# A change to a kernel

A Trainium2 kernel in raw Bass. Each change is traced through the code before it is run; then its result is given, and at the end why.

## The inputs

From the reference program:

~~~python
kernel_name = 'mk_decoder_postln_d1_seqx_r2_1c31dc'
~~~

The reference program's inputs, by name, type and shape:

~~~text
x: float32 [8, 512, 512]
ctx_1024: float32 [8, 512, 512]
L0_attn_qn_w: float32 [512]
L0_attn_qn_b: float32 [512]
L0_attn_q_w: float32 [512, 512]
L0_attn_q_b: float32 [512]
L0_attn_kvn_w: float32 [512]
L0_attn_kvn_b: float32 [512]
L0_attn_kv_w: float32 [512, 1024]
L0_attn_kv_b: float32 [1024]
L0_attn_out_w: float32 [512, 512]
L0_attn_out_b: float32 [512]
L0_attn_ln_w: float32 [32]
L0_attn_ln_b: float32 [32]
L0_attn_rh_w: float32 [512, 1]
L0_attn_rh_b: float32 [1]
L0_xattn_Wq: float32 [512, 512]
L0_xattn_Wk: float32 [512, 512]
L0_xattn_Wv: float32 [512, 512]
L0_ffn_cn_w1: float32 [512, 512]
L0_ffn_cn_b1: float32 [512]
L0_ffn_cn_w2: float32 [512, 256]
L0_ffn_cn_b2: float32 [256]
L0_ffn_cn_w3: float32 [256, 128]
L0_ffn_cn_b3: float32 [128]
L0_ffn_cn_w4: float32 [128, 1]
L0_ffn_cn_b4: float32 [1]
L0_ffn_gc_w1: float32 [512, 256]
L0_ffn_gc_b1: float32 [256]
L0_ffn_gc_w2: float32 [256, 128]
L0_ffn_gc_b2: float32 [128]
L0_ffn_gc_w3: float32 [128, 1]
L0_ffn_gc_b3: float32 [1]
L0_ffn_adaptive_range: float32 [1]
~~~

## The kernel

This version passes the check below. Parts that the changes do not touch are left out, as marked.

~~~python
from contextlib import ExitStack
import numpy as np
import concourse.bass as bass
from concourse import mybir
F32 = mybir.dt.float32
F32R = mybir.dt.float32r
ACT = mybir.ActivationFunctionType
ALU = mybir.AluOpType
AX_X = mybir.AxisListType.X
P = 128
B, S, D = 8, 512, 512
T = S // P
K = D // P
H, HD = 16, 32
# ... lines 15 to 17 left out
EPS = 1e-5
# ... lines 19 to 21 left out
PROJECT_DONE = (4, 8, 9, 10, 12, 14, 15, 16, 16, 16, 16, 16, 16, 16, 16, 16)
# ... lines 23 to 33 left out
ROW = 3 * HD
# ... lines 35 to 45 left out
    def next(self):
        self.n += 1
        return self.base + self.n
# ... lines 49 to 59 left out
        def sem(name):
            return ctx.enter_context(nc.semaphore("r_" + name))
# ... lines 62 to 65 left out
            self.xn = sb("xn", [P, 2, T, D])
# ... lines 67 to 78 left out
        self.x_in, self.c_in = [sem("x_in0"), sem("x_in1")], sem("c_in")
# ... lines 80 to 86 left out
        at = slice(half * K // 2, (half + 1) * K // 2)
# ... lines 88 to 90 left out
def attention_phase(nc, x, x1, w, ctx_in, w_next, ret):
    ctx = ExitStack()
    with ctx:
        def sb(name, shape, dt=F32):
            return ctx.enter_context(nc.sbuf_tensor("a_" + name, shape, dt))
        def sem(name):
            return ctx.enter_context(nc.semaphore("a_" + name))
# ... lines 98 to 121 left out
        minus_half = sb("minus_half", [P, T * HG])
# ... lines 123 to 138 left out
        with nc.sbuf_tensor("a_raw_q", [P, K, G, GQ], F32) as raw_q:
# ... lines 140 to 156 left out
        x_in, xvar_done, xrstd_done = sem("x_in"), sem("xvar_done"), sem("xrstd_done")
# ... lines 158 to 160 left out
        turned, mean_done, centred, squared = sem("turned"), sem("mean_done"), sem("centred"), sem("squared")
# ... lines 162 to 170 left out
        dve_step, pool_step = sem("dve_step"), sem("pool_step")
# ... lines 172 to 185 left out
        def run(unit):
# ... lines 187 to 190 left out
        def _(sp):
            def regroup(U, par):
# ... lines 193 to 195 left out
                for h in range(HG):
                    src = slice(h * HD, (h + 1) * HD)
# ... lines 198 to 200 left out
            def regroup_side(U, par, s):
                c = SIDES[s]
                sp.wait_ge(nTlo_done, 2 * U + s + 1)
                for h in range(HG):
                    src = slice(h * HD, (h + 1) * HD)
# ... lines 206 to 247 left out
        def _(pool):
# ... lines 249 to 259 left out
            def rotate(U, s):
# ... lines 261 to 279 left out
                nc.gpsimd.tensor_tensor(nv[:, :, :, HD // 2:HD], a0, a1, ALU.add).then_inc(turned, 1)
            def wide(a):
                return a.unsqueeze(2).broadcast_to((P, T * HG, HD))
            def centre(U, s):
                c = SIDES[s]
                pool.wait_ge(mean_done, 2 * U + s + 1)
                nc.gpsimd.tensor_tensor(n[:, c], n[:, c], wide(mean[:, c]), ALU.subtract).then_inc(centred, 1)
            def head_norm(U, s):
                c = SIDES[s]
                pool.wait_ge(var_done, 2 * U + s + 1)
                nc.gpsimd.tensor_tensor(rstd[:, c], rstd[:, c], minus_half[:, :], ALU.pow).then_inc(pool_step, 1)
# ... lines 291 to 300 left out
            def add_bias(b, t):
                pool.wait_ge(y_in, 16 * (b + 1))
                nc.gpsimd.tensor_tensor(y[:, t, :], y[:, t, :], out_bias[:, :], ALU.add).then_inc(y_biased, 1)
# ... lines 304 to 340 left out
            nc.gpsimd.tensor_tensor(ret.rstd[:, :], ret.rstd[:, :], minus_half[:, 0:T], ALU.pow).then_inc(ret.xrstd_done, 1)
        @block.vector
        def _(dve):
# ... lines 344 to 351 left out
            def x_stats(b, t):
                if t == 0:
                    dve.wait_ge(x_in, 16 * (b + 1))
# ... lines 355 to 358 left out
            def x_moments(b):
# ... lines 360 to 365 left out
                nc.vector.tensor_scalar(rstd_x[:, :], moments[:, :, 1], 1.0, EPS, ALU.mult, ALU.add).then_inc(xvar_done, 1)
            def x_radius():
                nc.vector.tensor_scalar(per_step[:, :], per_step[:, :], rh_b[:, 0:1], 0.01, ALU.add, ALU.mult).then_inc(dve_step, 1)
# ... lines 369 to 375 left out
                nc.vector.tensor_scalar(eps_next[:, :], per_step[:, :], EPS, None, ALU.mult).then_inc(dve_step, 1)
# ... lines 377 to 384 left out
            def z_low(b, t):
                at = slice(t * P, (t + 1) * P)
                dve.wait_ge(zhi_done, T * b + t + 1)
                nc.vector.tensor_tensor(zT_lo[:, :, at], bank_exp[t % 2][:, :].rearrange("p (k n) -> p k n", k=K),
                                        zT_hi[:, :, at].bitcast(F32), ALU.subtract).then_inc(zlo_done, 1)
            def save_qkv(U, g, t, bank):
                dve.wait_ge(qkv_done, T * U + t + 1)
                if t == 0:
                    if counts(U):
                        dve.wait_ge(turned, 2 * U)
                nc.vector.tensor_tensor(qk[:, t].rearrange("p h i -> p (h i)"), bank[:, 0:2 * GQ],
                                        qkv_bias[:, g, 0:2 * GQ], ALU.add)
                nc.vector.tensor_tensor(v[:, g, t, :], bank[:, 2 * GQ:3 * GQ],
                                        qkv_bias[:, g, 2 * GQ:3 * GQ], ALU.add).then_inc(qkv_saved, 1)
            def head_mean(U, s):
                c = SIDES[s]
                dve.wait_ge(turned, 2 * U + s + 1)
                nc.vector.tensor_reduce(mean[:, c], n[:, c], AX_X, ALU.add).then_inc(dve_step, 1)
                dve.wait_ge(dve_step, steps.next())
                nc.vector.tensor_scalar(mean[:, c], mean[:, c], 1.0 / HD, None, ALU.mult).then_inc(mean_done, 1)
            def head_var(U, s, first_of_batch):
# ... lines 406 to 410 left out
                nc.vector.tensor_reduce(rstd[:, c], turn[:, c, :].rearrange("p (n i) -> p n i", i=HD), AX_X, ALU.add).then_inc(dve_step, 1)
                dve.wait_ge(dve_step, steps.next())
                var = rstd[:, c].rearrange("p (t h) -> p t h", t=T)
                nc.vector.scalar_tensor_tensor(var, var, 1.0 / HD, eps_now[:, :].unsqueeze(2).broadcast_to((P, T, HG)),
                                               ALU.mult, ALU.add).then_inc(var_done, 1)
            def turn_low(U, s, bank):
                c = SIDES[s]
                dve.wait_ge(nThi_done, 2 * U + s + 1)
                nc.vector.tensor_tensor(nT_lo[:, c, :], bank[:, :], nT_hi[:, c, :].bitcast(F32),
                                        ALU.subtract).then_inc(nTlo_done, 1)
# ... lines 421 to 446 left out
            def attn_low(W, g):
                dve.wait_ge(attn_high, W + 1)
                nc.vector.tensor_tensor(attnT_lo[:, g, :], bank_o[:, :], attnT_hi[:, g, :].bitcast(F32),
                                        ALU.subtract).then_inc(attnT_done, 1)
            def add_out(b, t, bank):
                dve.wait_ge(y_biased, T * b + t + 1)
                dve.wait_ge(out_done, T * b + t + 1)
                nc.vector.tensor_tensor(y[:, t, :], bank[:, :], y[:, t, :],
                                        ALU.add).then_inc(y_sum, 1)
            def next_lower(m, half):
                raw, hi, lo = ret.split_part(m, half)
                dve.wait_ge(ret.w_high, SPLITS.index((m, half)) + 1)
                nc.vector.tensor_tensor(lo, raw, hi.bitcast(F32), ALU.subtract).then_inc(ret.w_low, 1)
            def next_stats():
                dve.wait_ge(ret.x_in[0], 16)
# ... lines 462 to 469 left out
                nc.vector.tensor_scalar(ret.rstd[:, :], ret.moments[:, :, 1], 1.0, EPS, ALU.mult, ALU.add).then_inc(ret.xvar_done, 1)
            def next_norm():
                dve.wait_ge(ret.xrstd_done, 1)
                for t in range(T):
                    nc.vector.tensor_scalar(ret.xn[:, 0, t, :], ret.xn[:, 0, t, :], ret.moments[:, t, 0:1], ret.rstd[:, t:t + 1],
                                            ALU.subtract, ALU.mult).then_inc(ret.x_done, 1)
# ... lines 476 to 532 left out
            def rotate(U, s):
# ... lines 534 to 545 left out
                nc.vector.tensor_tensor(nv[:, :, :, 0:HD // 2], a0, a1, ALU.subtract).then_inc(dve_step, 1)
# ... lines 547 to 550 left out
                nc.vector.tensor_tensor(nv[:, :, :, HD // 2:HD], a0, a1, ALU.add).then_inc(turned, 1)
            dve.wait_ge(x_in, 16)
# ... lines 553 to 595 left out
            nc.vector.tensor_tensor(wo_lo[:, :, :], raw_out, wo_hi[:, :, :].bitcast(F32), ALU.subtract).then_inc(out_low, 1)
# ... lines 597 to 623 left out
        def _(act):
            def x_norm(b, t):
# ... lines 626 to 628 left out
                nc.scalar.activation(z[:, t, :], z[:, t, :], ACT.Identity, bias=shift_x[:, t:t + 1],
                                     scale=rstd_x[:, t:t + 1]).then_inc(z_done, 1)
            def z_high(b, t):
# ... lines 632 to 635 left out
                nc.scalar.activation(zT_hi[:, :, at], bank_exp[t % 2][:, :].rearrange("p (k n) -> p k n", k=K),
                                     ACT.Copy).then_inc(zhi_done, 1)
# ... lines 638 to 641 left out
            def turn_high(U, s, bank):
# ... lines 643 to 647 left out
                nc.scalar.activation(nT_hi[:, c, :], bank[:, :], ACT.Copy).then_inc(nThi_done, 1)
            def sum_exps(U, par, i):
# ... lines 650 to 653 left out
                nc.scalar.activation(bank_max[i % NB][:, :], bank_max[i % NB][:, :], ACT.Exp,
                                     bias=neg_max[:, t, ROW + h:ROW + h + 1],
                                     accum_out=sums[:, par, t, h:h + 1]).then_inc(summed, 1)
            def save_inverse(U):
# ... lines 658 to 660 left out
                nc.scalar.activation(inverse[:, :], bank_t[0][:, :], ACT.Copy).then_inc(inverse_saved, 1)
            def save_max(U, par):
                act.wait_ge(maxrow_done, U + 1)
                for h in range(2):
                    nc.scalar.activation(stack[ROW:ROW + HG, par, h, :], bank_max[1][ROW:ROW + HG, :],
                                         ACT.Copy).then_inc(maxrow_saved, 1)
# ... lines 667 to 672 left out
            def attn_hi(W, g):
# ... lines 674 to 676 left out
                nc.scalar.activation(attnT_hi[:, g, :], bank_o[:, :], ACT.Copy).then_inc(attn_high, 1)
            def next_higher(m, half):
                raw, hi, lo = ret.split_part(m, half)
                act.wait_ge(ret.load_w, 16 * 3)
                nc.scalar.activation(hi, raw, ACT.Copy).then_inc(ret.w_high, 1)
# ... lines 682 to 707 left out
            def w_higher(k, c, g0, g1):
                raw = raw_q[:, k, g0:g1] if c == 0 else raw_kv[:, k, c - 1, g0:g1]
                return nc.scalar.activation(w_hi[:, k, g0:g1, c * GQ:(c + 1) * GQ], raw, ACT.Copy,
                                            scale=norm_wb[:, min(c, 1), k:k + 1])
# ... lines 712 to 725 left out
            nc.scalar.activation(wo_hi[:, :, :], raw_out, ACT.Copy).then_inc(out_high, 1)
# ... lines 727 to 741 left out
        def _(pe):
# ... lines 743 to 815 left out
            def project_item(b, g, m):
                U = G * b + g
                t, k = divmod(m, K)
                one = 1 if g == 0 else 2
                if k == 0:
# ... lines 821 to 829 left out
                    else:
                        pe.wait_ge(qkv_saved, T * (U + 3) + t + 1 - one)
# ... lines 832 to 859 left out
            def unit(b, g, left, more):
                U = G * b + g
                for i in range(T * HG):
# ... lines 863 to 865 left out
                    items = list(within(PROJECT_DONE, i)) if left >= 3 else []
# ... lines 867 to 909 left out
            def bias_products(g0, g1):
                for c in range(3):
                    for k in range(K):
                        src = raw_q[:, k, g0:g1] if c == 0 else raw_kv[:, k, c - 1, g0:g1]
# ... lines 914 to 950 left out
            pe.wait_ge(attnT_done, G * B)
# ... lines 952 to 974 left out
class Coupling:
    def __init__(self, nc, ctx):
        def sem(name):
            return ctx.enter_context(nc.semaphore("f_" + name))
# ... lines 979 to 997 left out
        self.x_in, self.split_low, self.last_out = sem("x_in"), sem("split_low"), sem("last_out")
# ... lines 999 to 1007 left out
def retention_phase(nc, x1, ctx_in, x2, w, ret, w_next, cou):
    with ExitStack() as ctx:
        def sb(name, shape, dt=F32):
            return ctx.enter_context(nc.sbuf_tensor("r_" + name, shape, dt))
        def sem(name):
            return ctx.enter_context(nc.semaphore("r_" + name))
        sb("room", [P, (ROOM_W + ROOM_Z + ROOM_STACK) // 4])
        part, xn, cn, stats, moments, rstd = ret.part, ret.xn, ret.cn, ret.stats, ret.moments, ret.rstd
# ... lines 1016 to 1018 left out
        minus_half = sb("minus_half", [P, T])
# ... lines 1020 to 1025 left out
        ystats, ymoments = sb("ystats", [P, T, 6]), sb("ymoments", [P, 2, T, 2])
        yrstd, yshift = sb("yrstd", [P, 2, T]), sb("yshift", [P, 2, T])
# ... lines 1028 to 1034 left out
        x_in, c_in = ret.x_in, ret.c_in
# ... lines 1036 to 1041 left out
        y_done, y_sum, x2_out = sem("y_done"), sem("y_sum"), [sem("x2_out0"), sem("x2_out1")]
        ystats_done, ymoments_done, yvar_done = sem("ystats_done"), sem("ymoments_done"), sem("yvar_done")
        yrstd_done, yshift_done, y_normed = sem("yrstd_done"), sem("yshift_done"), sem("y_normed")
        dve_step, pool_step = sem("dve_step"), sem("pool_step")
# ... lines 1046 to 1048 left out
        def a_batch(do, b, par, nxt=True):
            ages = {"now": (b, par), "next": (b + 1, 1 - par) if nxt else None}
# ... lines 1051 to 1053 left out
        def run(do, tables=lambda: None):
# ... lines 1055 to 1064 left out
        def _(sp):
            def load_in(b, par, pairs):
                if counts(32 * pairs):
                    sp.wait_ge(x2_out[par], 32 * pairs)
                sp.dma_start(xn[:, par], rows(x1, b)).then_inc(x_in[par], 16)
# ... lines 1070 to 1072 left out
            def store(b, par):
                out = rows(x2, b)
                for half in range(2):
                    at = slice(2 * half, 2 * half + 2)
                    sp.wait_ge(y_normed, T * b + 2 * half + 2)
                    sp.dma_start(out[:, at], xn[:, par, at]).then_inc(cou.last_out if b == B - 1 else x2_out[par], 16)
            for dst, src in loads:
                sp.dma_start(dst, src).then_inc(load, 16)
# ... lines 1081 to 1083 left out
            sp.wait_ge(v_done, T * B)
            sp.dma_start(cou.raw1, w_next["cn_w1"].rearrange("(k p) n -> p k n", p=P)).then_inc(cou.load_first, 16)
            sp.dma_start(cou.xn[:, :, :], rows(x2, 0)).then_inc(cou.x_in, 16)
# ... lines 1087 to 1089 left out
            for dst, src in loads_w:
                sp.dma_start(dst, src).then_inc(cou.load, 16)
# ... lines 1092 to 1096 left out
            for dst, src in loads_small:
                sp.dma_start(dst, src).then_inc(cou.load_small, 16)
            store(B - 1, 1)
            sp.wait_ge(cou.load_small, 16 * len(loads_small))
            for par in range(2):
                sp.wait_ge(x2_out[par], 32 * (B // 2 - par))
        @block.gpsimd
        def _(pool):
# ... lines 1105 to 1109 left out
            nc.gpsimd.memset(minus_half[:, :], -0.5).then_inc(pool_step, 1)
            pool.wait_ge(pool_step, steps.next())
            def x_rstd(b, par, _):
                pool.wait_ge(xvar_done, b + 1)
                nc.gpsimd.tensor_tensor(rstd[:, :], rstd[:, :], minus_half[:, :], ALU.pow).then_inc(xrstd_done, 1)
            def rotate(b, par, j):
# ... lines 1116 to 1118 left out
                nc.gpsimd.tensor_tensor(a[:, 2], a[:, 2], a[:, 3], ALU.add).then_inc(turned_kq, 1)
            def out_rstd(b, par, half):
                at = slice(2 * half, 2 * half + 2)
                pool.wait_ge(yvar_done, 2 * b + half + 1)
                nc.gpsimd.tensor_tensor(yrstd[:, par, at], yrstd[:, par, at], minus_half[:, 0:2], ALU.pow).then_inc(yrstd_done, 1)
                pool.wait_ge(yrstd_done, 2 * b + half + 1)
                nc.gpsimd.tensor_tensor(yshift[:, par, at], yshift[:, par, at], yrstd[:, par, at], ALU.mult).then_inc(yshift_done, 1)
# ... lines 1126 to 1130 left out
        def _(dve):
            steps = Steps()
            def x_stats(b, par, _):
                dve.wait_ge(x_in[par], 8 * (b - par) + 16)
# ... lines 1135 to 1142 left out
                nc.vector.tensor_scalar(rstd[:, :], moments[:, :, 1], 1.0, EPS, ALU.mult, ALU.add).then_inc(xvar_done, 1)
            def normalise_x(b, par, half):
                dve.wait_ge(xrstd_done, b + 1)
                for t in (2 * half, 2 * half + 1):
                    nc.vector.tensor_scalar(xn[:, par, t, :], xn[:, par, t, :], moments[:, t, 0:1], rstd[:, t:t + 1],
                                            ALU.subtract, ALU.mult).then_inc(x_done, 1)
            def turned(b, par, arg):
# ... lines 1150 to 1152 left out
                nc.vector.tensor_tensor(inT_lo[:, m, :, at], bank_in[m][t][:, :].rearrange("p (k n) -> p k n", k=K),
                                        inT_hi[:, m, :, at].bitcast(F32), ALU.subtract).then_inc(t_lo, 1)
# ... lines 1155 to 1173 left out
            def v_low(b, par, t):
                dve.wait_ge(v_hi_done, T * b + t + 1)
                nc.vector.tensor_tensor(v_lo[:, t, :], bank_t[t % 2][:, :], v_hi[:, t, :].bitcast(F32),
                                        ALU.subtract).then_inc(v_lo_done, 1)
# ... lines 1178 to 1186 left out
            def scores_low(b, par, mt):
                n = S - mt * P
                dve.wait_ge(s_hi_done, T * b + mt + 1)
                nc.vector.tensor_tensor(s_lo[:, mt, S - n:S], part[:, mt % 2, 0, 0:n],
                                        s_hi[:, mt, S - n:S].bitcast(F32), ALU.subtract).then_inc(s_lo_done, 1)
            def add_out(b, par, t):
                dve.wait_ge(y_done, T * b + t + 1)
                nc.vector.tensor_tensor(xn[:, par, t, :], bank_s[t % 2][:, :], xn[:, par, t, :], ALU.add).then_inc(y_sum, 1)
                dve.wait_ge(y_sum, T * b + t + 1)
                nc.vector.bn_stats(ystats[:, t, :], xn[:, par, t, :]).then_inc(ystats_done, 1)
            def out_moments(b, par, half):
# ... lines 1198 to 1204 left out
                nc.vector.tensor_scalar(yrstd[:, par, at], ymoments[:, par, at, 1], 1.0, EPS, ALU.mult, ALU.add).then_inc(yvar_done, 1)
            def next_lower(b, par, i):
                raw, sign, hi, lo = cou.splits()[i]
                dve.wait_ge(cou.split_high, i + 1)
                nc.vector.scalar_tensor_tensor(lo, raw, sign, hi.bitcast(F32), ALU.mult, ALU.subtract).then_inc(cou.split_low, 1)
            do = {"x_stats": x_stats, "x_norm": normalise_x, "turned": turned, "rotate": multiply, "kq_out": kq_low,
                  "v_out": v_low, "mask": mask_scores, "s_out": scores_low, "add": add_out,
                  "moments": out_moments, "c_split": next_lower}
            run(do, lambda: dve.wait_ge(load, 16 * len(loads)))
        @block.scalar
        def _(act):
            def turned(b, par, arg):
# ... lines 1217 to 1224 left out
                nc.scalar.activation(inT_hi[:, m, :, at], bank_in[m][t][:, :].rearrange("p (k n) -> p k n", k=K),
                                     ACT.Copy).then_inc(t_hi, 1)
# ... lines 1227 to 1234 left out
            def v_high(b, par, t):
                act.wait_ge(v_done, T * b + t + 1)
                if counts(b):
                    act.wait_ge(y_done, T * b)
                nc.scalar.activation(v_hi[:, t, :], bank_t[t % 2][:, :], ACT.Copy).then_inc(v_hi_done, 1)
            def scores_high(b, par, mt):
                n = S - mt * P
                act.wait_ge(s_masked, T * b + mt + 1)
                nc.scalar.activation(s_hi[:, mt, S - n:S], part[:, mt % 2, 0, 0:n], ACT.Copy).then_inc(s_hi_done, 1)
            def normalise_out(b, par, half):
                act.wait_ge(yshift_done, 2 * b + half + 1)
                for t in (2 * half, 2 * half + 1):
                    nc.scalar.activation(xn[:, par, t, :], xn[:, par, t, :], ACT.Identity, bias=yshift[:, par, t:t + 1],
                                         scale=yrstd[:, par, t:t + 1]).then_inc(y_normed, 1)
            def next_higher(b, par, i):
                raw, sign, hi, lo = cou.splits()[i]
                act.wait_ge(cou.load_first, 16)
                nc.scalar.activation(hi, raw, ACT.Copy, scale=sign).then_inc(cou.split_high, 1)
# ... lines 1253 to 1255 left out
        def _(pe):
# ... lines 1257 to 1261 left out
            def turn(b, par, arg):
# ... lines 1263 to 1275 left out
                src = xn[:, par, t] if m == 0 else cn[:, t]
# ... lines 1277 to 1279 left out
            def project_pair(b, par, j):
                m, half = divmod(j, 2)
                src = 1 - m
# ... lines 1283 to 1315 left out
            def weigh(b, par, t):
                at = slice(t * P, (t + 1) * P)
# ... lines 1318 to 1327 left out
                last.then_inc(y_done, 1)
            pe.wait_ge(const_done, 1)
            pe.wait_ge(ret.w_low, len(SPLITS))
            run({"pair": project_pair, "v": project_v, "turn": turn, "scores": scores, "weigh": weigh})
CYCLES = 3
STAGES = [
    ("first", "new", 0), ("l3", "run", 0), ("scale", "old", 0), ("first_out", "new", 0), ("l3_out", "run", 0),
    ("factors", "old", 0), ("first_low", "new", 0), ("first", "new", (1, 0)), ("z", "run", 0), ("first", "new", (1, 1)),
    ("couple", "run", 0), ("first", "new", 2), ("first_out", "new", 1), ("first", "new", 3),
    ("mul", "run", (1, 0)), ("mul", "run", (1, 1)), ("mix", "run", (1, 0)), ("mix", "run", (1, 1)),
    ("mul", "run", (1, 2)), ("mix", "run", (1, 2)), ("mixed", "run", (1, 0)), ("l2", "run", (1, 0)),
    ("mul", "run", (1, 3)), ("mix", "run", (1, 3)), ("mixed", "run", (1, 1)), ("l2", "run", (1, 1)),
    ("mixed", "run", (1, 2)), ("l2", "run", (1, 2)), ("mixed", "run", (1, 3)), ("l2", "run", (1, 3)),
    ("y_scale", "old", 0), ("y_scale", "old", 1), ("first_low", "new", 1), ("y", "old", 0), ("y", "old", 1), ("first_out", "new", 2), ("second", "new", 0),
    ("l2_out", "run", 1), ("y_scale", "old", 2), ("y_scale", "old", 3), ("first_out", "new", 3), ("second_out", "new", 0), ("first_low", "new", 2),
    ("l3", "run", 1), ("twist", "run", 0), ("l3_out", "run", 1), ("second", "new", 1),
    ("twist", "run", 1), ("first_low", "new", 3), ("second_out", "new", 1), ("z", "run", 1), ("gate", "new", 0),
    ("couple", "run", 1),
    ("second", "new", 2), ("gate", "new", 1), ("second", "new", 3),
    ("mul", "run", (2, 0)), ("mul", "run", (2, 1)), ("mix", "run", (2, 0)), ("mix", "run", (2, 1)),
    ("mul", "run", (2, 2)), ("mix", "run", (2, 2)), ("mixed", "run", (2, 0)), ("l2", "run", (2, 0)),
    ("mul", "run", (2, 3)), ("mix", "run", (2, 3)), ("mixed", "run", (2, 1)),
    ("l2", "run", (2, 1)), ("second_out", "new", 2), ("mixed", "run", (2, 2)), ("l2", "run", (2, 2)),
    ("mixed", "run", (2, 3)), ("l2", "run", (2, 3)), ("sums", "run", 0), ("second_out", "new", 3),
    ("y", "old", 2),
# ... lines 1353 to 1361 stand in the diff
            return ctx.enter_context(nc.sbuf_tensor("f_" + name, shape, dt))
        def sem(name):
            return ctx.enter_context(nc.semaphore("f_" + name))
        xT_hi, xT_lo = sb("xT_hi", [P, 2, K, S], F32R), sb("xT_lo", [P, 2, K, S], F32R)
        tw = sb("tw", [P, 2, K, S])
        sb("room", [P, (ROOM_Z + ROOM_STACK) // 4])
        xf, xn, xw, gw1, gw2, gw3 = cou.xf, cou.xn, cou.xw, cou.gw1, cou.gw2, cou.gw3
        w1_hi, w1_lo, w2_hi, w2_lo = cou.w1_hi, cou.w1_lo, cou.w2_hi, cou.w2_lo
        w3_hi, w3_lo, w4_hi, w4_lo = cou.w3_hi, cou.w3_lo, cou.w4_hi, cou.w4_lo
        biases, derived = cou.biases, cou.derived
        ident = sb("ident", [P, P])
        minus_half = sb("minus_half", [P, T])
# ... lines 1374 to 1384 left out
        scale, turned_rows, crossed = sb("scale", [P, 3, T]), sb("turned_rows", [P, 3, T]), sb("crossed", [P, 2, T])
        y = sb("y", [P, T, D])
        ystats, ymoments = sb("ystats", [P, T, 6]), sb("ymoments", [P, T, 2])
        yrstd, yshift = sb("yrstd", [P, T]), sb("yshift", [P, T])
# ... lines 1389 to 1392 left out
        const_done, x_in, xf_in = sem("const_done"), cou.x_in, sem("xf_in")
        twisted = sem("twisted")
        t_done, t_hi, t_lo = sem("t_done"), sem("t_hi"), sem("t_lo")
        first_done, first_hi, first_lo, first_saved = sem("first_done"), sem("first_hi"), sem("first_lo"), sem("first_saved")
        second_done, second_saved = sem("second_done"), sem("second_saved")
        mixed_done, mix_hi, mix_lo = sem("mixed_done"), sem("mix_hi"), sem("mix_lo")
        l2_done, l2_hi, l2_lo = sem("l2_done"), sem("l2_hi"), sem("l2_lo")
        l3_done, l3_hi, l3_lo = sem("l3_done"), sem("l3_hi"), sem("l3_lo")
        z_done, tanh_done, coupled = sem("z_done"), sem("tanh_done"), sem("coupled")
        mean_done, g_done, g_act, base_done = sem("mean_done"), sem("g_done"), sem("g_act"), sem("base_done")
        scale_t, scale_done, y_scaled, yvar_done = sem("scale_t"), sem("scale_done"), sem("y_scaled"), sem("yvar_done")
        yrstd_done, yshift_done, y_done, y_out = sem("yrstd_done"), sem("yshift_done"), sem("y_done"), sem("y_out")
# ... lines 1405 to 1412 stand in the diff
            for name, _, arg in STAGES:
                if name in ("transpose", "turned") and name in do:
                    do[name](0, 0, arg)
            if "split" in do:
                for i in range(K, 9):
# ... lines 1418 to 1424 stand in the diff
                sp.wait_ge(t_done, T * b)
                if b == B - 1:
                    sp.wait_ge(cou.last_out, 32)
                sp.dma_start(xn[:, :, :], rows(x2, b)).then_inc(x_in, 16)
            def load_xf(b):
                if counts(b):
                    sp.wait_ge(yvar_done, b)
                else:
                    sp.wait_ge(cou.split_low, 9)
                sp.dma_start(xf[:, :, :], rows(x2, b)).then_inc(xf_in, 16)
            def store_y(b):
                sp.wait_ge(y_done, T * b + T)
# ... lines 1437 to 1450 stand in the diff
            nc.gpsimd.memset(ident[:, :], 0.0).then_inc(pool_step, 1)
            pool.wait_ge(pool_step, steps.next())
            nc.gpsimd.affine_select(out=ident[:, :], in_=ident[:, :], compare_op=ALU.not_equal, fill=1.0,
                                    base=0, pattern=[[-1, P]], channel_multiplier=1).then_inc(const_done, 1)
# ... lines 1455 to 1460 stand in the diff
        @block.vector
        def _(dve):
            steps = Steps()
            def lower(lo, a, hi):
                return nc.vector.tensor_tensor(lo, a, hi.bitcast(F32), ALU.subtract)
            def moments_of(stats, moments, var, done):
                step = steps.next()
                dve.wait_ge(dve_step, step)
                for t in range(T):
                    last = nc.vector.bn_aggr(moments[:, t, :], stats[:, t, :])
                last.then_inc(dve_step, 1)
                dve.wait_ge(dve_step, steps.next())
                nc.vector.tensor_scalar(var[:, :], moments[:, :, 1], 1.0, EPS, ALU.mult, ALU.add).then_inc(done, 1)
            def turned(b, par, t):
                at = slice(t * P, (t + 1) * P)
# ... lines 1476 to 1481 left out
                nc.vector.tensor_reduce(sums[:, t, :], bank, AX_X, ALU.add)
                lower(xT_lo[:, par, :, at], bank, xT_hi[:, par, :, at]).then_inc(t_lo, 1)
                if t == T - 1:
# ... lines 1485 to 1487 left out
                    nc.vector.tensor_reduce(mean[:, :], sums[:, :, :].rearrange("p t k -> p k t"), AX_X, ALU.add).then_inc(dve_step, 1)
# ... lines 1489 to 1493 left out
            def split(i):
                raw, sign, hi, lo = cou.splits()[i]
                dve.wait_ge(cou.split_high, i + 1)
                nc.vector.scalar_tensor_tensor(lo, raw, sign, hi.bitcast(F32), ALU.mult, ALU.subtract).then_inc(cou.split_low, 1)
            def gate(b, par, step):
                if step == 2:
                    dve.wait_ge(g_act, 3 * b + 3)
                    nc.vector.tensor_scalar(base[:, par:par + 1], gtanh[:, :], derived[:, 3:4], 0.1, ALU.mult, ALU.add).then_inc(base_done, 1)
            multiplied = {}
            def mul(b, par, arg):
# ... lines 1504 to 1515 left out
            def mix(b, par, arg):
# ... lines 1517 to 1524 left out
                nc.vector.tensor_tensor(mixed[:, j, :], at, term[:, j % 2, :], ALU.add).then_inc(mixed_done, 1)
            def twist(b, par, half):
# ... lines 1527 to 1533 left out
                for j in (2 * half, 2 * half + 1):
                    dve.wait_ge(dve_step, multiplied[j])
                    nc.vector.tensor_tensor(tw[:, par, j, :], tw[:, par, j, :], term[:, j % 2, :], ALU.subtract).then_inc(twisted, 1)
# ... lines 1537 to 1547 left out
            def couple(b, par, c):
                dve.wait_ge(tanh_done, CYCLES * b + c + 1)
                if c == 0:
                    dve.wait_ge(base_done, b + 1)
                    nc.vector.tensor_scalar(beta[:, :], coupling[:, :], derived[:, 2:3], base[:, par:par + 1],
                                            ALU.mult, ALU.add).then_inc(coupled, 1)
                    return
                nc.vector.tensor_scalar(coupling[:, :], coupling[:, :], derived[:, 2:3], base[:, par:par + 1], ALU.mult, ALU.add).then_inc(dve_step, 1)
                dve.wait_ge(dve_step, steps.next())
            def add_couplings(b, par, _):
# ... lines 1558 to 1561 left out
                nc.vector.tensor_scalar(alpha[:, :], product, -1.0, 1.0, ALU.mult, ALU.add)
                nc.vector.tensor_tensor(beta[:, :], beta[:, :], coupling[:, :], ALU.add).then_inc(coupled, 1)
# ... lines 1564 to 1567 left out
            def final_factors(b, par, _):
                dve.wait_ge(scale_done, b + 1)
                third, first, second = (turned_rows[:, i, :] for i in range(3))
                nc.vector.tensor_scalar(third, third, derived[:, 2:3], base[:, par:par + 1], ALU.mult, ALU.add).then_inc(dve_step, 1)
                dve.wait_ge(dve_step, steps.next())
                if counts(b):
                    dve.wait_ge(y_scaled, T * b)
                nc.vector.tensor_tensor(crossed[:, 0, :], third, second, ALU.mult)
                nc.vector.tensor_tensor(crossed[:, 1, :], third, first, ALU.mult).then_inc(dve_step, 1)
                dve.wait_ge(dve_step, steps.next())
                nc.vector.scalar_tensor_tensor(scale[:, 0, :], crossed[:, 0, :], -1.0, first, ALU.mult, ALU.add).then_inc(dve_step, 1)
                nc.vector.tensor_tensor(scale[:, 1, :], second, crossed[:, 1, :], ALU.add)
                nc.vector.scalar_tensor_tensor(scale[:, 2, :], second, -1.0, crossed[:, 1, :], ALU.mult, ALU.subtract)
# ... lines 1581 to 1587 stand in the diff
                    last = nc.vector.scalar_tensor_tensor(y[:, t, at], xf[:, t, src * P:(src + 1) * P],
                                                          scale[:, sign, t:t + 1], y[:, t, at], ALU.mult, ALU.add)
                last.then_inc(dve_step, 1)
                dve.wait_ge(dve_step, steps.next())
                last = nc.vector.bn_stats(ystats[:, t, :], y[:, t, :])
                if t == T - 1:
# ... lines 1594 to 1599 stand in the diff
                     "mul": mul, "mix": mix, "mixed": mixed_out, "twist": twist, "l2_out": l2_out, "l3_out": l3_out,
                     "couple": couple, "sums": add_couplings, "scale": take_scale, "factors": final_factors, "y": add_twist,
                     "y_shift": shift_y})
        @block.scalar
        def _(act):
            def turned(b, par, t):
                at = slice(t * P, (t + 1) * P)
                act.wait_ge(t_done, T * b + t + 1)
                if counts(K * (b - 1)):
                    act.wait_ge(second_done, K * (b - 1))
                nc.scalar.activation(xT_hi[:, par, :, at], bank_w[t % 3][:, :].rearrange("p (k n) -> p k n", k=K),
                                     ACT.Copy).then_inc(t_hi, 1)
            def split(i):
                raw, sign, hi, lo = cou.splits()[i]
                act.wait_ge(cou.load, 16 * 3)
                nc.scalar.activation(hi, raw, ACT.Copy, scale=sign).then_inc(cou.split_high, 1)
            def gelu(full, hi, bank, bias):
                nc.scalar.activation(full, bank, ACT.Gelu, bias=biases[:, bias:bias + 1])
                return nc.scalar.activation(hi, bank, ACT.Gelu, bias=biases[:, bias:bias + 1])
            def first_out(b, par, j):
# ... lines 1620 to 1630 left out
                nc.scalar.activation(xw[:, par, j, :], bank[:, :], ACT.Copy).then_inc(first_saved, 1)
            def second_out(b, par, j):
# ... lines 1633 to 1635 left out
                nc.scalar.activation(tw[:, par, j, :], bank_w[(T + K + j) % 3][:, :], ACT.Copy).then_inc(second_saved, 1)
            def gate(b, par, step):
                act.wait_ge(g_done, 3 * b + step + 1)
                if step == 0:
                    for m in range(2):
                        last = nc.scalar.activation(gh[:, m:m + 1], bank_g[:, m:m + 1], ACT.Gelu, bias=biases[:, 7 + m:8 + m])
                elif step == 1:
                    last = nc.scalar.activation(gh[:, 2:3], bank_g[:, 2:3], ACT.Gelu, bias=biases[:, 9:10])
                else:
                    if counts(b):
                        act.wait_ge(base_done, b)
                    last = nc.scalar.activation(gtanh[:, :], bank_g[:, 3:4], ACT.Tanh, bias=derived[:, 1:2], scale=0.5)
                last.then_inc(g_act, 1)
            def mix(b, par, arg):
                c, j = arg
# ... lines 1651 to 1674 left out
            def tanh(b, par, c):
                act.wait_ge(z_done, CYCLES * b + c + 1)
                if c > 0:
                    act.wait_ge(coupled, 2 * b + c)
                elif counts(b):
                    act.wait_ge(scale_t, b)
                nc.scalar.activation(coupling[:, :], bank_z[:, :], ACT.Tanh, bias=derived[:, 0:1], scale=0.5).then_inc(tanh_done, 1)
            def couple(b, par, c):
# ... lines 1683 to 1688 stand in the diff
                    if counts(b):
# ... lines 1690 to 1697 stand in the diff
                     "y_scale": scale_y, "y_norm": y_norm})
        @block.tensor
        def _(pe):
            mm = nc.tensor.matmul
            TWIST = (K + 1, 3, 0, K)
            def three(bank, a_hi, a_lo, b_hi, b_lo, first, last):
                mm(bank, a_hi, b_hi, start=first, stop=False)
                mm(bank, a_lo, b_hi, start=False, stop=False)
                return mm(bank, a_hi, b_lo, start=False, stop=last)
            def transpose(b, par, t):
                pe.wait_ge(x_in, 16 * (b + 1))
# ... lines 1709 to 1712 left out
                for k in range(K):
                    last = nc.tensor.transpose(bank_w[t % 3][:, k * P:(k + 1) * P], xn[:, t, k * P:(k + 1) * P], ident[:, :])
                last.then_inc(t_done, 1)
            def first(b, par, arg):
                j, half = arg if isinstance(arg, tuple) else (arg, None)
# ... lines 1718 to 1722 left out
                at = slice(j * P, (j + 1) * P)
# ... lines 1724 to 1727 left out
            def second(b, par, j):
# ... lines 1729 to 1734 left out
                at = slice(j * P, (j + 1) * P)
# ... lines 1736 to 1809 left out
def xpos_tables():
# ... lines 1811 to 1813 left out
    scale = np.power(base[None, :].astype(np.float64), (pos / f(512.0))[:, None].astype(np.float64)).astype(f)
# ... lines 1815 to 1849 left out
~~~

## The check

Each version is built for the chip and then run in the instruction-level simulator with its race detector on. The run must end, and the outputs must be finite and agree with the reference within bounds. A version can fail by a data race, a semaphore race, a deadlock, NaN or inf, wrong values, a read of memory that it has not written, or a refusal by the build. The simulator fills memory that was never written with NaN and refuses most reads of bytes that still belong to an earlier tile. The race detector takes semaphore waits and drains, with what follows from them, as order. Queue order serves between TensorE's matmuls and transposes, except in the row-tile case below; on another engine it does not order a compute instruction's write after an earlier compute instruction's read, whatever the distance. It also counts as data races, when nothing orders them, two engines on one PSUM bank and 32-partition quadrant, reads included; two matmuls from different row tiles of one tiling mode into one bank and quadrant; and two Pool instructions in which different Q7 cores both read or both write the same 16 partitions, the cores being counted from each operand's start partition. A wait on an engine's compute instruction covers its earlier compute instructions. Most reads of SBUF or PSUM bytes last written under another tensor's name are refused, padding included.

## Change 1, to the kernel above

~~~diff
--- before.py
+++ after.py
@@ -1353,9 +1353,15 @@
     ("transpose", "next", 0), ("transpose", "next", 1), ("transpose", "next", 2), ("l2_out", "run", 2), ("y", "old", 3),
     ("l3", "run", 2), ("y_moments", "old", 0), ("l3_out", "run", 2), ("turned", "next", 0), ("turned", "next", 1),
     ("y_shift", "old", 0), ("l2", "new", (0, 0)), ("l2", "new", (0, 1)), ("z", "run", 2), ("transpose", "next", 3),
-    ("turned", "next", 2), ("y_norm", "old", 0), ("y_norm", "old", 1), ("turned", "next", 3), ("tanh", "run", 2),
+    ("turned", "next", 2), ("turned", "next", 3), ("y_norm", "old", 0), ("y_norm", "old", 1), ("tanh", "run", 2),
     ("l2", "new", (0, 2)), ("l2", "new", (0, 3)), ("l2_out", "new", 0), ("gate", "new", 2),
     ("y_norm", "old", 2), ("y_norm", "old", 3)]
+def drain_stages():
+    stages = list(STAGES)
+    for c in (1, 2):
+        mul, mix = stages.index(("mul", "run", (c, 1))), stages.index(("mix", "run", (c, 0)))
+        stages[mul], stages[mix] = stages[mix], stages[mul]
+    return stages
 def coupling_phase(nc, x2, out, cou):
     with ExitStack() as ctx:
         def sb(name, shape, dt=F32):
@@ -1405,8 +1411,8 @@
         scale_ready = sem("scale_ready")
         dve_step, pool_step = sem("dve_step"), sem("pool_step")
         block = ctx.enter_context(nc.Block())
-        def a_pass(do, **ages):
-            for name, age, arg in STAGES:
+        def a_pass(do, stages, **ages):
+            for name, age, arg in stages:
                 if ages.get(age) is not None and name in do:
                     do[name](*ages[age], arg)
         def run_all(do):
@@ -1418,7 +1424,7 @@
                     do["split"](i)
             for b in range(B + 2):
                 at = {"new": b, "next": b + 1, "run": b - 1, "old": b - 2}
-                a_pass(do, **{age: (n, n % 2) for age, n in at.items() if 0 <= n < B})
+                a_pass(do, drain_stages() if b == B else STAGES, **{age: (n, n % 2) for age, n in at.items() if 0 <= n < B})
         @block.sync
         def _(sp):
             def load_x(b):
@@ -1437,14 +1443,16 @@
                 sp.dma_start(rows(out, b), y[:, :, :]).then_inc(y_out, 16)
             load_x(1)
             for b in range(B + 2):
-                if b >= 2:
+                if 2 <= b <= B:
                     load_xf(b - 2)
                 if b >= 3:
                     store_y(b - 3)
                 if b + 2 < B:
                     load_x(b + 2)
-            store_y(B - 1)
-            sp.wait_ge(y_out, 16 * B)
+            for t in range(T):
+                sp.wait_ge(y_done, T * (B - 1) + t + 1 + (t == T - 1))
+                sp.dma_start(out[B - 1, t * P:(t + 1) * P, :], y[:, t, :]).then_inc(y_out, 16)
+            sp.wait_ge(y_out, 16 * (B - 1) + 16 * T)
         @block.gpsimd
         def _(pool):
             steps = Steps()
@@ -1455,6 +1463,14 @@
             nc.gpsimd.memset(minus_half[:, :], -0.5).then_inc(pool_step, 1)
             pool.wait_ge(pool_step, steps.next())
             def y_moments(b, par, _):
+                if b == B - 1:
+                    for t in range(T):
+                        one = slice(t, t + 1)
+                        pool.wait_ge(yvar_done, b + t + 1)
+                        nc.gpsimd.tensor_tensor(yrstd[:, one], yrstd[:, one], minus_half[:, one], ALU.pow).then_inc(yrstd_done, 1)
+                        pool.wait_ge(yrstd_done, b + t + 1)
+                        nc.gpsimd.tensor_tensor(yshift[:, one], yshift[:, one], yrstd[:, one], ALU.mult).then_inc(yshift_done, 1)
+                    return
                 pool.wait_ge(yvar_done, b + 1)
                 nc.gpsimd.tensor_tensor(yrstd[:, :], yrstd[:, :], minus_half[:, :], ALU.pow).then_inc(yrstd_done, 1)
             run_all({"y_moments": y_moments})
@@ -1581,7 +1597,24 @@
                 dve.wait_ge(dve_step, steps.next())
                 nc.vector.tensor_scalar(scale[:, 0, :], scale[:, 0, :], 1.0, None, ALU.add).then_inc(scale_ready, 1)
                 dve.wait_ge(scale_ready, b + 1)
+            def last_rows(b, t):
+                one = slice(t, t + 1)
+                dve.wait_ge(y_scaled, T * b + t + 1)
+                nc.vector.scalar_tensor_tensor(y[:, t, :], xn[:, t, :], scale[:, 0, one], y[:, t, :], ALU.mult,
+                                               ALU.add).then_inc(dve_step, 1)
+                dve.wait_ge(dve_step, steps.next())
+                nc.vector.bn_stats(ystats[:, t, :], y[:, t, :]).then_inc(dve_step, 1)
+                dve.wait_ge(dve_step, steps.next())
+                nc.vector.bn_aggr(ymoments[:, t, :], ystats[:, t, :]).then_inc(dve_step, 1)
+                dve.wait_ge(dve_step, steps.next())
+                if t == 0:
+                    dve.wait_ge(y_done, T * b)
+                nc.vector.tensor_scalar(yshift[:, one], ymoments[:, t, 0:1], -1.0, None, ALU.mult)
+                nc.vector.tensor_scalar(yrstd[:, one], ymoments[:, t, 1:2], 1.0, EPS, ALU.mult, ALU.add).then_inc(yvar_done, 1)
             def add_twist(b, par, t):
+                if b == B - 1:
+                    last_rows(b, t)
+                    return
                 dve.wait_ge(y_scaled, T * b + t + 1)
                 for q, (src, sign) in enumerate(((2, 1), (3, 2), (0, 2), (1, 1))):
                     at = slice(q * P, (q + 1) * P)
@@ -1594,6 +1627,12 @@
                     last.then_inc(dve_step, 1)
                     moments_of(ystats, ymoments, yrstd, yvar_done)
             def shift_y(b, par, _):
+                if b == B - 1:
+                    half = slice(D // 2, D)
+                    dve.wait_ge(yshift_done, b + T)
+                    nc.vector.tensor_scalar(y[:, T - 1, half], y[:, T - 1, half], ymoments[:, T - 1, 0:1], yrstd[:, T - 1:T],
+                                            ALU.subtract, ALU.mult).then_inc(y_done, 1)
+                    return
                 dve.wait_ge(yrstd_done, b + 1)
                 nc.vector.scalar_tensor_tensor(yshift[:, :], ymoments[:, :, 0], -1.0, yrstd[:, :], ALU.mult, ALU.mult).then_inc(yshift_done, 1)
             run_all({"split": split, "turned": turned, "first_low": first_low, "gate": gate,
@@ -1683,6 +1722,16 @@
                 if c < 2:
                     tanh(b, par, c)
             def scale_y(b, par, t):
+                if b == B - 1:
+                    if t == 0:
+                        act.wait_ge(scale_ready, b + 1)
+                        act.wait_ge(x_in, 16 * B)
+                        act.wait_ge(y_out, 16 * b)
+                    for q, (src, sign) in enumerate(((2, 1), (3, 2), (0, 2), (1, 1))):
+                        last = nc.scalar.activation(y[:, t, q * P:(q + 1) * P], xn[:, t, src * P:(src + 1) * P], ACT.Copy,
+                                                    scale=scale[:, sign, t:t + 1])
+                    last.then_inc(y_scaled, 1)
+                    return
                 if t == 0:
                     act.wait_ge(scale_ready, b + 1)
                     act.wait_ge(xf_in, 16 * (b + 1))
@@ -1690,8 +1739,9 @@
                         act.wait_ge(y_out, 16 * b)
                 nc.scalar.activation(y[:, t, :], xf[:, t, :], ACT.Copy, scale=scale[:, 0, t:t + 1]).then_inc(y_scaled, 1)
             def y_norm(b, par, t):
-                act.wait_ge(yshift_done, b + 1)
-                nc.scalar.activation(y[:, t, :], y[:, t, :], ACT.Identity, bias=yshift[:, t:t + 1],
+                act.wait_ge(yshift_done, b + 1 + (t if b == B - 1 else 0))
+                at = slice(0, D // 2 if b == B - 1 and t == T - 1 else D)
+                nc.scalar.activation(y[:, t, at], y[:, t, at], ACT.Identity, bias=yshift[:, t:t + 1],
                                      scale=yrstd[:, t:t + 1]).then_inc(y_done, 1)
             run_all({"split": split, "turned": turned, "first_out": first_out, "second_out": second_out,
                      "gate": gate, "mix": mix, "l2_out": l2_out, "l3_out": l3_out, "couple": couple, "tanh": tanh,
~~~

### Trace

1. The hunks in order.
 - STAGES: ("turned","next",3) moves ahead of y_norm 0 and 1.
 - `drain_stages` swaps ("mul",(c,1)) with ("mix",(c,0)) for c = 1, 2. `a_pass` takes a list and `run_all` uses the swapped one at b == B.
 - SP: load_xf covers batches 0..6 only. The last store becomes four DMAs on y_done and y_out.
 - Pool: y_moments for batch 7 works per column on yrstd and yshift, counting yrstd_done and yshift_done.
 - DVE: `last_rows` touches y, xn, scale, ystats, ymoments, yshift, yrstd, yvar_done and dve_step. `shift_y` for batch 7 normalises half of y[:,3] and increments y_done.
 - ACT: scale_y for batch 7 reads xn. y_norm has new waits and writes a half row at t = 3.

2. STAGES move. Could ACT block in turned(3) while y_norm is needed for it? PE transpose 3 comes earlier in the list, and its bank `bank_w[t % 3]` is bank 0, freed by turned(0), also earlier. Its input for batch b+1 is loaded in SP iteration b-1, behind store_y(b-4), whose y_norm belongs to pass b-2. No printed wait leads back to y_norm of pass b. Closed.

3. Drain list. At b = 8 the order is mul 0, mix 0, mul 1, mix 1, mul 2. DVE mix takes its step from `multiplied[j]`, set by mul j, which still precedes it. `term[:, j % 2, :]` has slot 0 for j = 0 and slot 1 for j = 1, so the swap reuses no slot sooner. `stages.index` finds both tuples. The mul body and the start of mix are left out, so their inner waits cannot be checked. Nothing printed fails.

4. xn as the source for batch 7. x_in receives 16 from the retention phase and 16 from each of load_x(1)..load_x(7), so 128. ACT waits `act.wait_ge(x_in, 16 * B)` = 128, which is exact. No load_x follows batch 7, since `if b + 2 < B` ends at b = 5. DVE reads xn after `dve.wait_ge(y_scaled, T * b + t + 1)`, hence after the ACT wait. Arithmetic: ACT writes the four crossed quarters, and DVE adds xn times scale[:,0]. That is the same sum as before in another order. Scalars are `scale[:, 0, one]`, [P,1] in fp32, legal.

5. xf. SP loads for b = 2..8 give load_xf(0)..load_xf(6), so xf_in ends at 112. Batch 6 waits 16*7 = 112, and batch 7 waits on x_in instead. No wait is left stranded.

6. y reuse in batch 7. ACT waits y_out 16*7 = 112. SP issues store_y(6) at b = 9, after y_done 28, and ACT's y_norm(6) ran in pass 8. No cycle, and the row stores of batch 7 can only come later. The final wait is 112 + 64 = 176, with seven stores plus four row stores giving 176. Exact.

7. `last_rows`, counts. Three dve_step increments are each followed by a wait on `steps.next()`. y feeds bn_stats, ystats feeds bn_aggr and ymoments feeds the two tensor_scalars, each behind its wait. Does bn_aggr overwrite ymoments while shift_y(6) still reads it? ACT y_norm(6) waited yshift_done ≥ 7, the increment of shift_y(6). ACT waits y_out ≥ 112 in scale_y(7), behind those norms, before y_scaled 29, which DVE waits for. Ordered. yshift and yrstd are overwritten after `dve.wait_ge(y_done, T * b)` = 28, all norms of batches 0..6. Batch 7 norms need yshift_done 8, which depends on this DVE code, so the 28 is unambiguous.

8. Pool, batch 7. yvar_done has 7 from batches 0..6, then 8, 9, 10, 11. Pool waits b+t+1 = 8..11. yrstd_done follows with 8..11, each waited before the multiply. The yshift column was written by the DVE instruction ahead of the yvar_done increment, and a wait covers earlier ones. DVE writes of column t+1 are disjoint from Pool's column t. All operands start at partition 0, so each core keeps to its own partitions. yshift_done was DVE's up to 7 and Pool's from 8. Pool's eighth depends on yvar_done 8, issued on DVE behind shift_y(6), so those two producers are ordered.

9. y_norm and shift_y, batch 7. ACT waits yshift_done 8, 9, 10, 11 for t = 0..3. DVE waits `dve.wait_ge(yshift_done, b + T)` = 11, then writes columns 256..511 of row 3. ACT writes columns 0..255 there, so the bytes are disjoint. yrstd[:,3] was produced before yshift_done 11. The data are sound up to here.

10. Who increments y_done? Batch 7 starts at 28. ACT adds four: `.then_inc(y_done, 1)` for t = 0, 1, 2, 3. DVE adds one in shift_y. Total 33. SP waits `T * (B - 1) + t + 1 + (t == T - 1)`: 29, 30, 31, 33. The last needs all five increments and is safe. Do 29, 30 and 31 necessarily mean ACT's rows 0, 1, 2?

11. What DVE's increment waits for: yshift_done 11, from Pool, from yvar_done 11, from DVE's own last_rows(3), from y_scaled 32. ACT issued y_scaled 32 before any y_norm of batch 7. Nothing in this chain depends on y_norm(7, 0), (7, 1) or (7, 2). ACT may be at row 0 when DVE finishes its half. Then y_done is 29 through DVE, and SP's DMA reads y[:,0,:] before it is normalised. Likewise 31 can be reached by ACT rows 0 and 1 plus DVE while row 2 is being written. The engines are independent, as the architecture page of the Trainium skill states, and only semaphores order them.

12. Does timing hide it? The Trainium skill gives an ACTIVATE of 512 elements well under a microsecond, while DVE spends several instructions on each row. ACT will probably be through row 2 before Pool releases row 3, so stored values would probably be right and no hang follows. The missing order remains: waits 29..31 can be met by different increments. That is a semaphore race whatever the values.

13. Weighing. Counts, shapes and reuse of xn, y and the statistics close. The one fault is y_done shared by ACT and DVE with intermediate thresholds. It would appear as a semaphore race on SP's waits 29..31, with a data race on y as its consequence on unlucky timing. The forecast is a semaphore race; what remains open is whether the detector judges only the increments as they arrived.

Verdict before the run: it fails with a semaphore race (chance of passing: 27 in 100).

### Result

The version failed with a semaphore race.

~~~text
SemaphoreRace: DVE (I-20220) increments semaphore 237:f_y_done from 31 to 32 and is not ordered after SP (I-18608)'s wait for it >= 29, which can be met by Activation (I-21438) (incremented it to 29) and also by this update: on hardware the wait may pass after either.
~~~

## Trying a fix

Step 11 found this fault: DVE (I-20220) is the increment in `shift_y`, and Activation (I-21438) the row 0 norm that meets SP's wait for 29. DVE's increment must follow the three row norms; waiting for 31 supplies that and keeps the split last row.

~~~diff
--- before.py
+++ after.py
@@ -1631,4 +1631,5 @@
                     half = slice(D // 2, D)
                     dve.wait_ge(yshift_done, b + T)
+                    dve.wait_ge(y_done, T * b + T - 1)
                     nc.vector.tensor_scalar(y[:, T - 1, half], y[:, T - 1, half], ymoments[:, T - 1, 0:1], yrstd[:, T - 1:T],
                                             ALU.subtract, ALU.mult).then_inc(y_done, 1)
~~~

DVE's increment now follows ACT's increments to 29, 30 and 31, which are those that SP's three waits count; 33 still needs both halves. ACT's first three norms need only Pool's 8 to 10, which do not depend on `shift_y`, so no cycle closes. The totals stay the same. What remains is a fault after this point, in the last half row or the final stores, and none is visible in the printed lines. Chance of passing: 93 in 100.

The patched version passed the check.

The run confirms that one wait cures the fault: the patched version passed the check, but was not run on a chip. DVE's increment can no longer meet SP's waits for 29 to 31. "DVE's increment must follow the three row norms" holds only while both engines share `y_done`; a semaphore of its own for DVE's half, awaited by SP before row 3, would do too. The patch gives up overlapping that half with ACT's norms of rows 0 to 2.

## Why change 1 failed

The message names one safe order: an increment that the wait does not count comes after that wait. An increment ordered after the ones that the wait counted is safe as well, and that is the order the patch supplies. The increment races only when it is ordered after neither.

Before the change ACT's `y_norm` was the only producer of `y_done`, and SP waited only for whole batches.

On a chip the stored output could be wrong: the architecture page of the Trainium skill says engines are ordered only by semaphores, so SP could store a row before it is normalised. That order of events was not run.

The trace in hindsight. The forecast was right. Steps 10 and 11 decided it, and both hold.

Step 12's guess that ACT gets through row 2 first fits the printed 31 to 32.

Steps 2 and 3 lean on left-out lines: the waits inside `transpose`, and the bodies of `mul` and `mix`. The patched version keeps both edits, so under this check those doubts are settled. It also keeps the `xn` source and the Pool columns, which steps 4 and 8 had found sound. The doubt in step 13, whether the detector judges only increments as they arrived, is settled too: it also considers an order that did not occur.

To carry over. When a change makes a second engine increment a semaphore whose intermediate values another engine waits on, check for each such wait that the new increment is ordered after it, ordered after the increments it counts, or required by it. A correct final total proves only the last wait.
